# A change to a kernel

A Trainium2 kernel in Tile for eight cores. Each change is traced through the code before it is run; then its result is given, and at the end why.

## The reference

~~~python
import numpy as np
import jax
import jax.numpy as jnp
def _softmax(x, axis=-1):
    return jax.nn.softmax(x, axis=axis)
def _gelu(x):
    return jax.nn.gelu(x, approximate=True)
def _silu(x):
    return jax.nn.silu(x)
def _sigmoid(x):
    return jax.nn.sigmoid(x)
def _layernorm(x, axis=-1, eps=1e-05):
    m = jnp.mean(x, axis=axis, keepdims=True)
    v = jnp.var(x, axis=axis, keepdims=True)
    return (x - m) / jnp.sqrt(v + eps)
def _scatter_add(tgt, idx, src, axis=0):
    return tgt.at[idx].add(src)
def _segment_sum(src, seg, n):
    return jax.ops.segment_sum(src, seg, n)
kernel_name = 'mk_recurrent_d1_jaxref_r8_f07194'
def setup_float32(seed: int=0):
    np.random.seed(seed)
    _w = jnp.asarray
    def _L0_attn_setup():
        import jax, jax.numpy as jnp
        import numpy as np
        key = jax.random.key(0)
        ks = jax.random.split(key, 5)
        B, S, D = (1, 512, 256)
        H, Dh = (16, 128)
        scale = 1.0 / np.sqrt(D).astype(np.float32)
        return {'x': jax.random.normal(ks[0], (B, S, D), dtype=jnp.float32), 'W_K': jax.random.normal(ks[1], (H, Dh, D), dtype=jnp.float32) * scale, 'W_Q': jax.random.normal(ks[2], (H, Dh, D), dtype=jnp.float32) * scale, 'W_V': jax.random.normal(ks[3], (H, Dh, D), dtype=jnp.float32) * scale, 'W_O': jax.random.normal(ks[4], (D, H * Dh), dtype=jnp.float32) * scale}
    _L0_attn_in = _L0_attn_setup()
    def _L0_ffn_setup():
        import jax, jax.numpy as jnp
        import numpy as np
        B_, S, D = (4, 512, 256)
        OUT = 256
        E, R = (8, 16)
        ALPHA = 32.0
        SCALING = ALPHA / R
        key = jax.random.key(0)
        ks = jax.random.split(key, 6)
        x = jax.random.normal(ks[0], (B_, S, D), dtype=jnp.float32)
        W_base = jax.random.normal(ks[1], (OUT, D), dtype=jnp.float32) * D ** (-0.5)
        b_base = jax.random.normal(ks[2], (OUT,), dtype=jnp.float32) * 0.01
        router_W = jax.random.normal(ks[3], (E, D), dtype=jnp.float32) * D ** (-0.5)
        A = jax.random.normal(ks[4], (E, R, D), dtype=jnp.float32) * D ** (-0.5)
        Bw = jax.random.normal(ks[5], (E, OUT, R), dtype=jnp.float32) * 0.02
        return {'x': x, 'W_base': W_base, 'b_base': b_base, 'router_W': router_W, 'A': A, 'Bw': Bw}
    _L0_ffn_in = _L0_ffn_setup()
    _d = {'L0_attn_x': _L0_attn_in['x'], 'L0_attn_W_K': _L0_attn_in['W_K'], 'L0_attn_W_Q': _L0_attn_in['W_Q'], 'L0_attn_W_V': _L0_attn_in['W_V'], 'L0_attn_W_O': _L0_attn_in['W_O'], 'L0_ffn_W_base': _L0_ffn_in['W_base'], 'L0_ffn_b_base': _L0_ffn_in['b_base'], 'L0_ffn_router_W': _L0_ffn_in['router_W'], 'L0_ffn_A': _L0_ffn_in['A'], 'L0_ffn_Bw': _L0_ffn_in['Bw']}
    _x0 = _d['L0_attn_x']
    _d['L0_attn_x'] = jax.random.normal(jax.random.fold_in(jax.random.key(0), 1), (1, 2048, 256), dtype=_x0.dtype)
    del _x0
    return _d
def reference_float32(L0_attn_x, L0_attn_W_K, L0_attn_W_Q, L0_attn_W_V, L0_attn_W_O, L0_ffn_W_base, L0_ffn_b_base, L0_ffn_router_W, L0_ffn_A, L0_ffn_Bw):
    def _L0_attn_ref(x, W_K, W_Q, W_V, W_O):
        import jax, jax.numpy as jnp
        import numpy as np
        b, pos, d_model = x.shape
        d_head = W_K.shape[1]
        k = jnp.einsum('ihd,bpd->biph', W_K, x)
        q = jnp.einsum('ihd,bpd->biph', W_Q, x)
        v = jnp.einsum('ihd,bpd->biph', W_V, x)
        scores = jnp.einsum('biph,biqh->biqp', k, q)
        mask = jnp.tril(jnp.ones((pos, pos), dtype=x.dtype))
        masked = scores * mask - jnp.float32(10000000000.0) * (1.0 - mask)
        attn = jax.nn.softmax(masked / jnp.sqrt(jnp.float32(d_head)), axis=-1)
        z = jnp.einsum('biqp,biph->biqh', attn, v)
        z_flat = jnp.transpose(z, (0, 2, 1, 3)).reshape(b, pos, -1)
        out = jnp.einsum('df,bqf->bqd', W_O, z_flat)
        return out
    def _L0_ffn_ref(x, W_base, b_base, router_W, A, Bw):
        import jax, jax.numpy as jnp
        import numpy as np
        B_, S, D = (4, 512, 256)
        OUT = 256
        E, R = (8, 16)
        ALPHA = 32.0
        SCALING = ALPHA / R
        base_out = jnp.einsum('bsd,od->bso', x, W_base) + b_base
        logits = jnp.einsum('bsd,ed->bse', jax.lax.stop_gradient(x), router_W)
        routing_probs = jax.nn.softmax(logits, axis=-1)
        expert_idx = jnp.argmax(routing_probs, axis=-1)
        onehot = jax.nn.one_hot(expert_idx, E, dtype=x.dtype)
        h = jnp.einsum('bsd,erd->bser', x, A)
        h = h * onehot[..., None]
        delta = jnp.einsum('bser,eor->bso', h, Bw)
        return base_out + delta * SCALING
    x = L0_attn_x
    xn = _layernorm(x, axis=-1)
    s = _L0_attn_ref(xn, L0_attn_W_K, L0_attn_W_Q, L0_attn_W_V, L0_attn_W_O)
    g = _silu(_L0_ffn_ref(xn, L0_ffn_W_base, L0_ffn_b_base, L0_ffn_router_W, L0_ffn_A, L0_ffn_Bw))
    x = x + s * g
    return x
_drawn_inputs = setup_float32
def setup_float32(seed=0):
    import zlib
    import numpy as np
    out = dict(_drawn_inputs(seed))
    spreads = {}
    factors = {'L0_ffn_b_base': 25.325}
    for name, (base, spread) in spreads.items():
        noise = np.random.default_rng([zlib.crc32(name.encode()), seed]).standard_normal(out[name].shape)
        drawn = base * np.exp(spread * noise) if base else spread * noise
        out[name] = jnp.asarray(drawn.astype(out[name].dtype))
    for name, factor in factors.items():
        out[name] = (out[name] * factor).astype(out[name].dtype)
    return out
def setup_inputs():
    return {k: jnp.asarray(v).astype(jnp.bfloat16) for k, v in setup_float32(0).items()}
def reference(**inputs):
    out = reference_float32(**{k: v.astype(jnp.float32) for k, v in inputs.items()})
    return jax.tree.map(lambda v: v.astype(jnp.bfloat16), out)
~~~

## The kernel

This version passes the check below.

~~~python
from collections import deque
from concourse import mybir
import concourse.bass as bass
BF = mybir.dt.bfloat16
F32 = mybir.dt.float32
U32 = mybir.dt.uint32
AF = mybir.ActivationFunctionType
ALU = mybir.AluOpType
ET = mybir.EngineType
GROUPS = [list(range(8))]
EPS = 1e-5
SCALE = 1.0 / float(128.0 ** 0.5)
def input_shard_spec():
    return {}
def kernel(tc, ins, outs):
    nc = tc.nc
    x = ins["L0_attn_x"]
    wq_d, wk_d, wv_d, wo_d = (ins["L0_attn_W_" + n] for n in "QKVO")
    wb_d, bb_d = ins["L0_ffn_W_base"], ins["L0_ffn_b_base"]
    rw_d, a_d, bw_d = ins["L0_ffn_router_W"], ins["L0_ffn_A"], ins["L0_ffn_Bw"]
    out = outs[0]
    pid = nc.sync.partition_id()
    pair = pid // 2
    half = pid % 2
    quad = pid // 4
    quarter = pid % 4
    with (
        tc.sbuf_pool(name="const", bufs=1) as cp,
        tc.sbuf_pool(name="work", bufs=2) as wp,
        tc.sbuf_pool(name="xnp", bufs=4) as xnp,
        tc.sbuf_pool(name="pexp", bufs=8) as pxp,
        tc.psum_pool(name="ps_s", bufs=3) as ps_s,
        tc.psum_pool(name="ps_z", bufs=3) as ps_z,
        tc.psum_pool(name="ps_m", bufs=2) as ps_m,
        tc.manual_schedule(engines={ET.PE, ET.Activation, ET.DVE, ET.Pool, ET.SP}),
    ):
        def S(shape, dt):
            return ps_s.tile(shape, dt, name="s")
        def Z(shape, dt):
            return ps_z.tile(shape, dt, name="z")
        def M(shape, dt):
            return ps_m.tile(shape, dt, name="m")
        xu = []
        for u in range(8):
            t = cp.tile([128, 2, 256], BF, name=f"xu{u}")
            xu.append(t)
        def load_x(eng, u):
            eng.dma_start(out=xu[u][:], in_=x[0, u * 256:(u + 1) * 256, :].rearrange("(t p) d -> p t d", p=128))
        for u in range(4):
            load_x(nc.scalar, u)
        w_sb = {}
        for n, d in (("k", wk_d), ("q", wq_d), ("v", wv_d)):
            t = cp.tile([128, 2, 256], BF, name="w" + n)
            nc.sync.dma_start(out=t[:], in_=d[bass.ds(pid * 2, 2), :, :].rearrange("h p d -> p h d"))
            w_sb[n] = t
        for u in range(4, 8):
            load_x(nc.sync, u)
        xo = cp.tile([128, 4, 256], BF, name="xo")
        nc.sync.dma_start(out=xo[:, 0, :], in_=x[0, bass.ds(pid * 128, 128), :])
        nc.sync.dma_start(out=xo[:, 1, :], in_=x[0, bass.ds(pair * 128 + 1024, 128), :])
        nc.sync.dma_start(out=xo[:, 2, :], in_=x[0, bass.ds(quad * 128 + 1536, 128), :])
        nc.sync.dma_start(out=xo[:, 3, :], in_=x[0, bass.ds(quad * 128 + 1792, 128), :])
        wo_sb = cp.tile([128, 2, 256], BF, name="wo")
        nc.sync.dma_start(out=wo_sb[:], in_=wo_d[:, bass.ds(pid * 256, 256)].rearrange("(b p) f -> p b f", p=128))
        a_sb = cp.tile([128, 256], BF, name="a_sb")
        nc.sync.dma_start(out=a_sb[:], in_=a_d[:, :, :].rearrange("e r d -> (e r) d"))
        rw_sb = cp.tile([8, 256], BF, name="rw_sb")
        nc.sync.dma_start(out=rw_sb[:], in_=rw_d[:, :])
        wb_sb = cp.tile([128, 4, 256], BF, name="wb")
        nc.sync.dma_start(out=wb_sb[:, 0:2, :], in_=wb_d[:, :].rearrange("(b p) d -> p b d", p=128))
        nc.sync.dma_start(out=wb_sb[:, 2, :], in_=wb_d[bass.ds(half * 128, 128), :])
        nc.sync.dma_start(out=wb_sb[0:64, 3, :], in_=wb_d[bass.ds(quarter * 64, 64), :])
        bw_sb = cp.tile([128, 4, 8, 16], BF, name="bw_sb")
        for b in range(2):
            nc.sync.dma_start(out=bw_sb[:, b, :, :], in_=bw_d[:, b * 128:(b + 1) * 128, :].rearrange("e p r -> p e r"))
        nc.sync.dma_start(out=bw_sb[:, 2, :, :], in_=bw_d[:, bass.ds(half * 128, 128), :].rearrange("e p r -> p e r"))
        nc.sync.dma_start(out=bw_sb[0:64, 3, :, :], in_=bw_d[:, bass.ds(quarter * 64, 64), :].rearrange("e p r -> p e r"))
        bb_sb = cp.tile([1, 448], BF, name="bb_sb")
        nc.sync.dma_start(out=bb_sb[:, 0:256], in_=bb_d[:].unsqueeze(0))
        nc.sync.dma_start(out=bb_sb[:, 256:384], in_=bb_d[bass.ds(half * 128, 128)].unsqueeze(0))
        nc.sync.dma_start(out=bb_sb[:, 384:448], in_=bb_d[bass.ds(quarter * 64, 64)].unsqueeze(0))
        xr = cp.tile([128, 256], BF, name="xr")
        nc.sync.dma_start(out=xr[:, 0:128], in_=x[0, bass.ds(pair * 128 + 1024, 128), bass.ds(half * 128, 128)])
        nc.sync.dma_start(out=xr[:, 128:192], in_=x[0, bass.ds(quad * 128 + 1536, 128), bass.ds(quarter * 64, 64)])
        nc.sync.dma_start(out=xr[:, 192:256], in_=x[0, bass.ds(quad * 128 + 1792, 128), bass.ds(quarter * 64, 64)])
        ones_f = cp.tile([128, 512], BF, name="ones_f")
        nc.vector.memset(ones_f[:], 1.0)
        ident = cp.tile([128, 128], BF, name="ident")
        nc.gpsimd.affine_select(out=ident[:], in_=ones_f[:, 0:128], pattern=[[-1, 128]], compare_op=ALU.is_equal, fill=0.0,
                                base=0, channel_multiplier=1)
        mask2 = cp.tile([128, 2, 128], BF, name="mask2")
        for i in range(2):
            nc.gpsimd.affine_select(out=mask2[:, i, :], in_=ones_f[:, 0:128], pattern=[[1, 128]], compare_op=ALU.is_ge,
                                    fill=0.0, base=0, channel_multiplier=-1)
        eps_t = cp.tile([128, 1], F32, name="eps_t")
        nc.vector.memset(eps_t[:], EPS)
        mhalf = cp.tile([128, 8], F32, name="mhalf")
        nc.gpsimd.memset(mhalf[:], -0.5)
        iota8 = cp.tile([128, 8], F32, name="iota8")
        nc.gpsimd.iota(iota8[:], pattern=[[1, 8]], base=0, channel_multiplier=0, allow_small_or_imprecise_dtypes=True)
        warm = Z([128, 512], F32)
        for i in range(8):
            nc.tensor.matmul(warm[:], ones_f[:, 0:128], ones_f[:], start=True, stop=True)
        V = cp.tile([128, 16, 2, 129], BF, name="V")
        nc.vector.memset(V[:, :, :, 128:129], 1.0)
        xnT = cp.tile([128, 2, 2048], BF, name="xnT")
        kT = cp.tile([128, 2, 2048], BF, name="kT")
        qT = cp.tile([128, 2, 2048], BF, name="qT")
        rz_all = cp.tile([128, 32], F32, name="rz_all")
        def acopy(o, i):
            nc.scalar.activation(o, i, AF.Copy)
        def vcopy(o, i):
            nc.vector.tensor_copy(o, i)
        ln = {}
        def ln_alloc(key, n):
            st = wp.tile([128, n, 6], F32, name=f"st{n}")
            mv = cp.tile([128, n, 2], F32, name=f"mv{key}")
            sd = cp.tile([128, n], F32, name=f"sd{key}")
            r = cp.tile([128, n], F32, name=f"rstd{key}")
            ln[key] = (mv, sd, r, st)
        def ln_bn(key, xt, t):
            nc.vector.bn_stats(ln[key][3][:, t, :], xt[:, t, :])
        def ln_aggr(key, n):
            mv, sd, r, st = ln[key]
            for t in range(n):
                nc.vector.bn_aggr(mv[:, t, :], st[:, t, :])
        def ln_sd(key):
            mv, sd, r, st = ln[key]
            nc.scalar.activation(sd[:], mv[:, :, 1], AF.Sqrt, bias=eps_t[:, 0:1])
        def ln_stats(key, xt, n):
            ln_alloc(key, n)
            for t in range(n):
                ln_bn(key, xt, t)
            ln_aggr(key, n)
        def ln_pow(key, n):
            mv, sd, r, st = ln[key]
            nc.gpsimd.tensor_scalar(out=sd[:], in0=mv[:, :, 1], scalar1=EPS, scalar2=None, op0=ALU.add)
            nc.gpsimd.tensor_tensor(out=r[:], in0=sd[:], in1=mhalf[:, 0:n], op=ALU.pow)
        def ln_rstd(key):
            nc.vector.reciprocal(ln[key][2][:], ln[key][1][:])
        xns = {}
        def ln_apply(u, engs):
            mv, _, r, _ = ln[u]
            xns[u] = xnp.tile([128, 2, 256], BF, name="xn")
            for t in range(2):
                e = nc.vector if engs[t] == "v" else nc.gpsimd
                e.tensor_scalar(out=xns[u][:, t, :], in0=xu[u][:, t, :], scalar1=mv[:, t, 0:1], scalar2=r[:, t:t + 1],
                                op0=ALU.subtract, op1=ALU.mult)
        def xpose(u):
            pt = M([128, 2, 256], BF)
            for t in range(2):
                for kb in range(2):
                    nc.tensor.transpose(pt[:, kb, t * 128:(t + 1) * 128], xns[u][:, t, kb * 128:(kb + 1) * 128], ident[:])
            acopy(xnT[:, :, u * 256:(u + 1) * 256], pt[:])
        wT = {}
        def wxpose(n, ev):
            pt = S([128, 2, 2, 128], BF)
            for kb in range(2):
                for h in range(2):
                    nc.tensor.transpose(pt[:, kb, h, :], w_sb[n][:, h, kb * 128:(kb + 1) * 128], ident[:])
            t = cp.tile([128, 2, 2, 128], BF, name="wT" + n)
            ev(t[:], pt[:])
            wT[n] = t
        def proj_kq(u, n, pool=None):
            us = slice(u * 256, (u + 1) * 256)
            pp = (pool or M)([128, 2, 256], F32)
            for h in range(2):
                for kb in range(2):
                    nc.tensor.matmul(pp[:, h, :], wT[n][:, kb, h, :], xnT[:, kb, us], start=(h == 0 and kb == 0),
                                     stop=(h == 1 and kb == 1), skip_group_check=True)
            ev = vcopy if (n == "q" and u >= 1) else acopy
            ev((kT if n == "k" else qT)[:, :, us], pp[:])
        def proj_v(u, pool=None):
            pp = (pool or M)([128, 2, 2, 128], F32)
            for t in range(2):
                tt = u * 2 + t
                for kb in range(2):
                    nc.tensor.matmul(pp[:, t, :, :], xnT[:, kb, tt * 128:(tt + 1) * 128], wT["v"][:, kb, :, :],
                                     start=(kb == 0 and t == 0), stop=(kb == 1 and t == 1), skip_group_check=True)
            vcopy(V[:, u * 2:u * 2 + 2, :, 0:128], pp[:])
        ln_stats(0, xu[0], 2)
        ln_sd(0)
        ln_alloc(1, 2)
        ln_bn(1, xu[1], 0)
        ln_rstd(0)
        ln_apply(0, "vv")
        ln_bn(1, xu[1], 1)
        ln_aggr(1, 2)
        wxpose("k", acopy)
        ln_sd(1)
        xpose(0)
        wxpose("q", acopy)
        ln_rstd(1)
        ln_apply(1, "vv")
        wxpose("v", vcopy)
        ln_stats(2, xu[2], 2)
        ln_pow(2, 2)
        proj_kq(0, "k", Z)
        xpose(1)
        proj_kq(0, "q", S)
        ln_stats(3, xu[3], 2)
        ln_pow(3, 2)
        proj_v(0, Z)
        ln_apply(2, "vv")
        proj_kq(1, "k", S)
        proj_kq(1, "q", Z)
        xpose(2)
        proj_v(1, S)
        ln_apply(3, "vp")
        xpose(3)
        for u in (4, 5):
            ln_stats(u, xu[u], 2)
            ln_pow(u, 2)
        ln_apply(4, "pp")
        wts = {}
        def t_wo():
            pt = M([128, 2, 256], BF)
            for h in range(2):
                for b in range(2):
                    nc.tensor.transpose(pt[:, h, b * 128:(b + 1) * 128], wo_sb[:, b, h * 128:(h + 1) * 128], ident[:])
            wts["wo"] = cp.tile([128, 2, 256], BF, name="woT")
            vcopy(wts["wo"][:], pt[:])
        def t_wb():
            pt = M([128, 2, 448], BF)
            for kb in range(2):
                for b in range(3):
                    nc.tensor.transpose(pt[:, kb, b * 128:(b + 1) * 128], wb_sb[:, b, kb * 128:(kb + 1) * 128], ident[:])
                nc.tensor.transpose(pt[:, kb, 384:448], wb_sb[0:64, 3, kb * 128:(kb + 1) * 128], ident[0:64, 0:64])
            wts["wb"] = cp.tile([128, 2, 448], BF, name="wbT")
            vcopy(wts["wb"][:], pt[:])
        def t_ar():
            pt = M([128, 2, 136], BF)
            for kb in range(2):
                nc.tensor.transpose(pt[:, kb, 0:128], a_sb[:, kb * 128:(kb + 1) * 128], ident[:])
                nc.tensor.transpose(pt[:, kb, 128:136], rw_sb[:, kb * 128:(kb + 1) * 128], ident[0:8, 0:8])
            wts["ar"] = cp.tile([128, 2, 136], BF, name="arT")
            vcopy(wts["ar"][:], pt[:])
        def t_bw():
            pt = M([128, 448], BF)
            nc.tensor.transpose(pt[:, 384:448], bw_sb[0:64, 3, :, :].rearrange("p e r -> p (e r)"), ident[0:64, 0:64])
            for b in range(3):
                nc.tensor.transpose(pt[:, b * 128:(b + 1) * 128], bw_sb[:, b, :, :].rearrange("p e r -> p (e r)"), ident[:])
            wts["bw"] = cp.tile([128, 448], BF, name="bwT")
            nc.vector.tensor_scalar(out=wts["bw"][:], in0=pt[:], scalar1=2.0, scalar2=None, op0=ALU.mult)
        gates = {}
        xhl = [cp.tile([128, 2, 256], BF, name=f"xhl{i}") for i in range(4)]
        def ffn_x(i):
            mvo, _, ro, _ = ln["o"]
            xf = wp.tile([128, 256], F32, name="xf")
            nc.gpsimd.tensor_scalar(out=xf[:], in0=xo[:, i, :], scalar1=mvo[:, i, 0:1], scalar2=ro[:, i:i + 1],
                                    op0=ALU.subtract, op1=ALU.mult)
            nc.gpsimd.tensor_copy(xhl[i][:, 0, :], xf[:])
            nc.gpsimd.tensor_tensor(out=xhl[i][:, 1, :], in0=xf[:], in1=xhl[i][:, 0, :], op=ALU.subtract)
        COLS = [(0, 256), (256, 128), (384, 64), (384, 64)]
        def ffn_tasks(i):
            st = {"x": xhl[i]}
            c0, n = COLS[i]
            def f1():
                pt = M([128, 2, 2, 128], BF)
                for l in range(2):
                    for kb in range(2):
                        nc.tensor.transpose(pt[:, l, kb, :], st["x"][:, l, kb * 128:(kb + 1) * 128], ident[:])
                st["xT"] = wp.tile([128, 2, 2, 128], BF, name="xoT")
                vcopy(st["xT"][:], pt[:])
            def f2():
                ph = M([128, 136], F32)
                arT, xT = wts["ar"], st["xT"]
                for kb in range(2):
                    nc.tensor.matmul(ph[:], xT[:, 0, kb, :], arT[:, kb, :], start=(kb == 0), stop=False, skip_group_check=True)
                for kb in range(2):
                    nc.tensor.matmul(ph[:, 128:136], xT[:, 1, kb, :], arT[:, kb, 128:136], start=False, stop=(kb == 1),
                                     skip_group_check=True)
                lg = wp.tile([128, 8], F32, name="lg")
                vcopy(lg[:], ph[:, 128:136])
                mx = wp.tile([128, 8], F32, name="mx")
                mi = wp.tile([128, 8], U32, name="mi")
                nc.vector.max_with_indices(mx[:], mi[:], lg[:])
                mif = wp.tile([128, 1], F32, name="mif")
                vcopy(mif[:], mi[:, 0:1])
                oh = wp.tile([128, 8], F32, name="oh")
                nc.vector.tensor_scalar(out=oh[:], in0=iota8[:], scalar1=mif[:, 0:1], scalar2=None, op0=ALU.is_equal)
                st["hm"] = wp.tile([128, 8, 16], BF, name="hm")
                nc.vector.tensor_tensor(out=st["hm"][:], in0=ph[:, 0:128].rearrange("p (e r) -> p e r", r=16),
                                        in1=oh[:].unsqueeze(2).to_broadcast([128, 8, 16]), op=ALU.mult)
            def f3():
                pt = M([128, 128], BF)
                nc.tensor.transpose(pt[:], st["hm"][:].rearrange("p e r -> p (e r)"), ident[:])
                st["hmT"] = wp.tile([128, 128], BF, name="hmT")
                vcopy(st["hmT"][:], pt[:])
            def f4():
                pb = M([128, n], F32)
                for kb in range(2):
                    nc.tensor.matmul(pb[:], st["xT"][:, 0, kb, :], wts["wb"][:, kb, c0:c0 + n], start=(kb == 0), stop=False)
                nc.tensor.matmul(pb[:], ones_f[0:1, 0:128], bb_sb[:, c0:c0 + n], start=False, stop=False)
                nc.tensor.matmul(pb[:], st["hmT"][:], wts["bw"][:, c0:c0 + n], start=False, stop=True)
                th = wp.tile([128, n], F32, name=f"th{n}")
                nc.scalar.activation(th[:], pb[:], AF.Tanh, scale=0.5)
                gates[i] = cp.tile([128, n], F32, name=f"gate{i}")
                nc.vector.scalar_tensor_tensor(out=gates[i][:], in0=th[:], scalar=1.0, in1=pb[:], op0=ALU.add, op1=ALU.mult)
            return [f1, f2, f3, f4]
        PT = [(0, 8), (8, 4), (12, 2), (14, 2)]
        part = [cp.tile([128, n, 256], BF, name=f"part{i}") for i, (_, n) in enumerate(PT)]
        bg = deque()
        cur = [0]
        def later(d, *fns, gap=2):
            base = cur[0] + d
            for i, f in enumerate(fns):
                bg.append((base + i * gap, f))
        def run_bg(limit=1):
            ready = [e for e in bg if e[0] <= cur[0]]
            for e in ready[:limit]:
                bg.remove(e)
                e[1]()
        def scores(s):
            qs, nq, h = s["qs"], s["nq"], s["h"]
            ps = S([128, 512], F32)
            p = pxp.tile([128, 512], BF, name="p")
            tot = 0
            for kt, off, q0 in s["tiles"]:
                n = nq - q0
                tot += n
                nc.tensor.matmul(ps[:, off:off + n], kT[:, h, kt * 128:(kt + 1) * 128], qT[:, h, qs + q0:qs + nq],
                                 start=(off == 0), stop=True, skip_group_check=True)
            nc.scalar.activation(p[:, 0:tot], ps[:, 0:tot], AF.Exp, scale=SCALE)
            s["p"] = p
        def mask(s):
            p = s["p"]
            if s["diag"]:
                w = 128 * len(s["tiles"])
                nc.vector.tensor_tensor(out=p[:, 0:w], in0=p[:, 0:w], in1=mask2[:].rearrange("p a b -> p (a b)")[:, 0:w],
                                        op=ALU.mult)
        zt = {}
        started = set()
        def av(s):
            qs, nq, h, p = s["qs"], s["nq"], s["h"], s["p"]
            for zi in range(nq // 256):
                key = (qs, h, zi)
                if s["first"]:
                    zt[key] = Z([128, 2, 129], F32)
                z = zt[key]
                todo = [(kt, off, q0, j) for kt, off, q0 in s["tiles"] for j in (2 * zi, 2 * zi + 1) if j * 128 >= q0]
                for i, (kt, off, q0, j) in enumerate(todo):
                    st = key not in started
                    started.add(key)
                    o = off + j * 128 - q0
                    nc.tensor.matmul(z[:, j % 2, :], p[:, o:o + 128], V[:, kt, h, :], start=st,
                                     stop=(s["last"] and i == len(todo) - 1), skip_group_check=True)
                if s["last"]:
                    norm(qs, h, zi)
            if s["last"]:
                d = [(lambda: zxpose(qs, nq, h))]
                if h == 1:
                    d += [(lambda zi=zi: oproj(qs, zi)) for zi in range(nq // 256)]
                if s["final"]:
                    for f in d:
                        f()
                else:
                    later(3, *d)
                if h == 1:
                    i = {512: 0, 1024: 1, 1536: 2}.get(qs)
                    if i is not None:
                        later(8, lambda: reduce_scatter(i))
                        later((24, 20, 14)[i], lambda: gate_out(i))
        zns, zTs = {}, {}
        def norm(qs, h, zi):
            z = zt[(qs, h, zi)]
            col = h * 16 + qs // 128 + 2 * zi
            if zi == 0:
                zns[(qs, h)] = wp.tile([128, 4, 128], BF, name="zn")
            rz = rz_all[:, col:col + 2]
            nc.vector.reciprocal(rz, z[:, :, 128])
            nc.vector.tensor_tensor(out=zns[(qs, h)][:, 2 * zi:2 * zi + 2, :], in0=z[:, :, 0:128],
                                    in1=rz.unsqueeze(2).to_broadcast([128, 2, 128]), op=ALU.mult)
        def zxpose(qs, nq, h):
            pt = M([128, 4, 128], BF)
            for j in range(nq // 128):
                nc.tensor.transpose(pt[:, j, :], zns[(qs, h)][:, j, :], ident[:])
            if h == 0:
                zTs[qs] = wp.tile([128, 2, 512], BF, name="zT")
            if qs == 1792 and h == 1:
                vcopy(zTs[qs][:, h, 0:128], pt[:, 0, :])
                acopy(zTs[qs][:, h, 128:256], pt[:, 1, :])
            else:
                vcopy(zTs[qs][:, h, 0:nq], pt[:].rearrange("p a b -> p (a b)")[:, 0:nq])
        def oproj(qs, zi):
            po = M([128, 2, 256], F32)
            for j2 in range(2):
                j = zi * 2 + j2
                for hh in range(2):
                    nc.tensor.matmul(po[:, j2, :], zTs[qs][:, hh, j * 128:(j + 1) * 128], wts["wo"][:, hh, :],
                                     start=(j2 == 0 and hh == 0), stop=(j2 == 1 and hh == 1), skip_group_check=True)
            t = qs // 128 + 2 * zi
            i = sum(t >= t0 for t0, _ in PT) - 1
            dst = part[i][:, t - PT[i][0]:t - PT[i][0] + 2, :]
            if qs == 1792:
                vcopy(dst[:, 0, :], po[:, 0, :])
                acopy(dst[:, 1, :], po[:, 1, :])
            else:
                vcopy(dst, po[:])
        srs = {}
        def by_rank(i):
            n = COLS[i][1]
            return part[i][:] if i == 0 else part[i][:].rearrange("p t (f d) -> p (t f) d", d=n)
        def reduce_scatter(i):
            sr = cp.tile([128, COLS[i][1]], BF, name=f"sr{i}")
            with tc.collective(replica_groups=GROUPS, shared_outs=[sr[:]], shared_ins=[part[i][:]], sems=1) as cc:
                (recv,) = cc.sems
                inc = cc.remote_dma_broadcast_einops(sr[:], by_rank(i), remote_sem=recv, reduce="R p S q -> S p q", op=ALU.add)
                cc.wait_inc(recv, inc, acquire=[sr[:]], acquire_for_writing=[part[i][:]])
            srs[i] = sr
        def alltoall(i):
            n = COLS[i][1]
            al = cp.tile([128, 8, n], BF, name="al")
            with tc.collective(replica_groups=GROUPS, shared_outs=[al[:]], sems=1) as cc:
                (recv,) = cc.sems
                inc = cc.remote_dma_broadcast_einops(al[:], by_rank(i), remote_sem=recv, rearrange="R p S q -> S p R q")
                cc.wait_inc(recv, inc, acquire=[al[:]])
            ps = M([128, n], F32)
            for r in range(8):
                nc.tensor.matmul(ps[:], ident[:], al[:, r, :], start=(r == 0), stop=(r == 7))
            srs[i] = ps
        def gate_out(i):
            n = COLS[i][1]
            sg = cp.tile([128, n], F32, name=f"sg{i}")
            nc.vector.scalar_tensor_tensor(out=sg[:], in0=srs[i][:], scalar=0.5, in1=gates[i][:], op0=ALU.mult, op1=ALU.mult)
            og = cp.tile([128, n], BF, name=f"og{i}")
            xres = (xo[:, 0, :], xr[:, 0:128], xr[:, 128:192], xr[:, 192:256])[i]
            nc.vector.tensor_tensor(out=og[:], in0=sg[:], in1=xres, op=ALU.add)
            ev = cp.tile([128, 8, n], BF, name=f"ev{i}")
            with tc.collective(replica_groups=GROUPS, shared_outs=[ev[:]], sems=1) as cc:
                (recv,) = cc.sems
                inc = cc.remote_dma_broadcast_einops(ev[:], og[:], remote_sem=recv, repeat="R p q -> S p R q")
                cc.wait_inc(recv, inc, acquire=[ev[:]])
            t0, nt = PT[i]
            nc.sync.dma_start(out=out[0, t0 * 128:(t0 + nt) * 128, :].rearrange("(t p) d -> p t d", p=128),
                              in_=ev[:].rearrange("p r q -> p (r q)").rearrange("p (t d) -> p t d", d=256))
        def block_steps(qs, nq):
            k0 = qs // 128
            if nq == 512:
                dg = [[(k0, 0, 0)], [(k0 + 3, 0, 384), (k0 + 1, 128, 128)], [(k0 + 2, 0, 256)]]
                full = [[(k, 0, 0)] for k in range(k0)]
            else:
                dg = [[(k0 + 1, 0, 128), (k0, 128, 0)]]
                full = [[(k, 0, 0), (k + 1, 256, 0)] for k in range(0, k0, 2)]
            lst = [(t, False) for t in full[:2]] + [(t, True) for t in dg] + [(t, False) for t in full[2:]]
            res = []
            for h in range(2):
                for i, (t, dd) in enumerate(lst):
                    last = i == len(lst) - 1
                    res.append(dict(qs=qs, nq=nq, h=h, tiles=t, diag=dd, first=(i == 0), last=last,
                                    final=(last and qs == 1792 and h == 1)))
            return res
        order = [s for qs, nq in ((0, 512), (512, 512), (1024, 512), (1536, 256), (1792, 256)) for s in block_steps(qs, nq)]
        emitted = [0, 0]
        def emit_scores(n):
            while emitted[0] < min(n, len(order)):
                scores(order[emitted[0]])
                emitted[0] += 1
        def emit_masks(n):
            while emitted[1] < min(n, len(order)):
                mask(order[emitted[1]])
                emitted[1] += 1
        def ln_late(u):
            ln_stats(u, xu[u], 2)
            ln_pow(u, 2)
            ln_apply(u, "pp")
        def ln_own():
            ln_stats("o", xo, 4)
            ln_pow("o", 4)
            for i in range(4):
                ffn_x(i)
        pinned = {}
        def pin(step, f, *args):
            pinned.setdefault(step, []).append((f, args))
        pin(0, proj_kq, 2, "q")
        pin(1, proj_kq, 3, "q")
        pin(2, proj_kq, 2, "k")
        pin(3, proj_kq, 3, "k")
        pin(4, proj_v, 2)
        pin(5, proj_v, 3)
        pin(5, ln_apply, 5, "pp")
        pin(6, xpose, 4)
        pin(7, ln_late, 6)
        pin(8, proj_kq, 4, "q")
        pin(10, xpose, 5)
        pin(11, ln_late, 7)
        pin(12, proj_kq, 5, "q")
        pin(13, proj_kq, 4, "k")
        pin(14, proj_kq, 5, "k")
        pin(15, ln_own)
        pin(16, proj_v, 4)
        pin(17, proj_v, 5)
        pin(20, xpose, 6)
        pin(22, proj_kq, 6, "q")
        pin(24, xpose, 7)
        pin(25, proj_v, 6)
        pin(28, proj_kq, 6, "k")
        pin(30, proj_kq, 7, "q")
        pin(31, proj_v, 7)
        pin(33, proj_kq, 7, "k")
        later(7, t_wo)
        later(20, t_wb, t_ar, t_bw)
        for i, d in enumerate((27, 37, 47, 54)):
            later(d, *ffn_tasks(i), gap=2)
        for i, s in enumerate(order):
            cur[0] = i
            emit_scores(i + 4)
            emit_masks(i + 3)
            av(s)
            for f, args in pinned.get(i, ()):
                f(*args)
            run_bg(1)
        while bg:
            cur[0] += 1
            run_bg(1)
        alltoall(3)
        gate_out(3)
~~~

## The check

Each version is built for the chip and then run in the instruction-level simulator with its race detector on. The run must end, and the outputs must be finite and agree with the reference within bounds. A version can fail by a data race, a semaphore race, a deadlock, NaN or inf, wrong values, a read of memory that it has not written, or a refusal by the build. The simulator fills memory that was never written with NaN and refuses most reads of bytes that still belong to an earlier tile. Tile gives a tile its slot at its first write; tiles of one tag take their slots in the order in which the code first writes them, while other ready work may be reordered; a deadlock over slots is found when the kernel is built. The race detector takes semaphore waits and drains, with what follows from them, as order. Queue order serves between TensorE's matmuls and transposes, except in the row-tile case below; on another engine it does not order a compute instruction's write after an earlier compute instruction's read, whatever the distance. It also counts as data races, when nothing orders them, two engines on one PSUM bank and 32-partition quadrant, reads included; two matmuls from different row tiles of one tiling mode into one bank and quadrant; and two Pool instructions in which different Q7 cores both read or both write the same 16 partitions, the cores being counted from each operand's start partition. A wait on an engine's compute instruction covers its earlier compute instructions. Most reads of SBUF or PSUM bytes last written under another tensor's name are refused, padding included.

## Change 1, to the kernel above

~~~diff
--- before.py
+++ after.py
@@ -124,9 +124,6 @@
             mv, sd, r, st = ln[key]
             for t in range(n):
                 nc.vector.bn_aggr(mv[:, t, :], st[:, t, :])
-        def ln_sd(key):
-            mv, sd, r, st = ln[key]
-            nc.scalar.activation(sd[:], mv[:, :, 1], AF.Sqrt, bias=eps_t[:, 0:1])
         def ln_stats(key, xt, n):
             ln_alloc(key, n)
             for t in range(n):
@@ -136,8 +133,6 @@
             mv, sd, r, st = ln[key]
             nc.gpsimd.tensor_scalar(out=sd[:], in0=mv[:, :, 1], scalar1=EPS, scalar2=None, op0=ALU.add)
             nc.gpsimd.tensor_tensor(out=r[:], in0=sd[:], in1=mhalf[:, 0:n], op=ALU.pow)
-        def ln_rstd(key):
-            nc.vector.reciprocal(ln[key][2][:], ln[key][1][:])
         xns = {}
         def ln_apply(u, engs):
             mv, _, r, _ = ln[u]
@@ -168,7 +163,7 @@
                 for kb in range(2):
                     nc.tensor.matmul(pp[:, h, :], wT[n][:, kb, h, :], xnT[:, kb, us], start=(h == 0 and kb == 0),
                                      stop=(h == 1 and kb == 1), skip_group_check=True)
-            ev = vcopy if (n == "q" and u >= 1) else acopy
+            ev = vcopy if (n == "q" and u >= 2) else acopy
             ev((kT if n == "k" else qT)[:, :, us], pp[:])
         def proj_v(u, pool=None):
             pp = (pool or M)([128, 2, 2, 128], F32)
@@ -179,39 +174,15 @@
                                      start=(kb == 0 and t == 0), stop=(kb == 1 and t == 1), skip_group_check=True)
             vcopy(V[:, u * 2:u * 2 + 2, :, 0:128], pp[:])
         ln_stats(0, xu[0], 2)
-        ln_sd(0)
-        ln_alloc(1, 2)
-        ln_bn(1, xu[1], 0)
-        ln_rstd(0)
+        ln_pow(0, 2)
+        ln_stats(1, xu[1], 2)
+        ln_pow(1, 2)
         ln_apply(0, "vv")
-        ln_bn(1, xu[1], 1)
-        ln_aggr(1, 2)
         wxpose("k", acopy)
-        ln_sd(1)
         xpose(0)
         wxpose("q", acopy)
-        ln_rstd(1)
         ln_apply(1, "vv")
         wxpose("v", vcopy)
-        ln_stats(2, xu[2], 2)
-        ln_pow(2, 2)
-        proj_kq(0, "k", Z)
-        xpose(1)
-        proj_kq(0, "q", S)
-        ln_stats(3, xu[3], 2)
-        ln_pow(3, 2)
-        proj_v(0, Z)
-        ln_apply(2, "vv")
-        proj_kq(1, "k", S)
-        proj_kq(1, "q", Z)
-        xpose(2)
-        proj_v(1, S)
-        ln_apply(3, "vp")
-        xpose(3)
-        for u in (4, 5):
-            ln_stats(u, xu[u], 2)
-            ln_pow(u, 2)
-        ln_apply(4, "pp")
         wts = {}
         def t_wo():
             pt = M([128, 2, 256], BF)
@@ -460,10 +431,10 @@
             while emitted[1] < min(n, len(order)):
                 mask(order[emitted[1]])
                 emitted[1] += 1
-        def ln_late(u):
+        def ln_late(u, engs="pp"):
             ln_stats(u, xu[u], 2)
             ln_pow(u, 2)
-            ln_apply(u, "pp")
+            ln_apply(u, engs)
         def ln_own():
             ln_stats("o", xo, 4)
             ln_pow("o", 4)
@@ -472,41 +443,59 @@
         pinned = {}
         def pin(step, f, *args):
             pinned.setdefault(step, []).append((f, args))
+        ln_stats(2, xu[2], 2)
+        ln_pow(2, 2)
+        proj_kq(0, "k", Z)
+        xpose(1)
+        proj_kq(0, "q", S)
+        proj_v(0, Z)
+        ln_stats(3, xu[3], 2)
+        ln_pow(3, 2)
+        proj_kq(1, "k", S)
+        ln_apply(2, "vv")
+        proj_kq(1, "q", Z)
+        proj_v(1, S)
+        ln_apply(3, "vv")
+        emit_scores(3)
+        xpose(2)
+        ln_late(4)
+        pin(0, xpose, 3)
         pin(0, proj_kq, 2, "q")
-        pin(1, proj_kq, 3, "q")
-        pin(2, proj_kq, 2, "k")
-        pin(3, proj_kq, 3, "k")
-        pin(4, proj_v, 2)
-        pin(5, proj_v, 3)
-        pin(5, ln_apply, 5, "pp")
-        pin(6, xpose, 4)
-        pin(7, ln_late, 6)
-        pin(8, proj_kq, 4, "q")
-        pin(10, xpose, 5)
-        pin(11, ln_late, 7)
+        pin(1, ln_late, 5)
+        pin(2, proj_kq, 3, "q")
+        pin(3, proj_kq, 2, "k")
+        pin(4, proj_kq, 3, "k")
+        pin(4, ln_late, 6)
+        pin(5, proj_v, 2)
+        pin(6, proj_v, 3)
+        pin(7, xpose, 4)
+        pin(7, ln_late, 7)
+        pin(9, xpose, 5)
+        pin(10, proj_kq, 4, "q")
         pin(12, proj_kq, 5, "q")
         pin(13, proj_kq, 4, "k")
+        pin(13, ln_own)
         pin(14, proj_kq, 5, "k")
-        pin(15, ln_own)
         pin(16, proj_v, 4)
-        pin(17, proj_v, 5)
-        pin(20, xpose, 6)
-        pin(22, proj_kq, 6, "q")
-        pin(24, xpose, 7)
+        pin(17, xpose, 6)
+        pin(18, proj_v, 5)
+        pin(21, proj_kq, 6, "q")
+        pin(22, xpose, 7)
         pin(25, proj_v, 6)
-        pin(28, proj_kq, 6, "k")
-        pin(30, proj_kq, 7, "q")
+        pin(27, proj_kq, 6, "k")
+        pin(29, proj_kq, 7, "q")
         pin(31, proj_v, 7)
         pin(33, proj_kq, 7, "k")
         later(7, t_wo)
         later(20, t_wb, t_ar, t_bw)
-        for i, d in enumerate((27, 37, 47, 54)):
-            later(d, *ffn_tasks(i), gap=2)
+        for i, d in enumerate((28, 38, 46, 54)):
+            for k, f in enumerate(ffn_tasks(i)):
+                later(d + (0, 3, 7, 9)[k], f)
         for i, s in enumerate(order):
             cur[0] = i
             emit_scores(i + 4)
+            av(s)
             emit_masks(i + 3)
-            av(s)
             for f, args in pinned.get(i, ()):
                 f(*args)
             run_bg(1)
~~~

### Trace

1. Hunks in order.
 - `ln_sd` and `ln_rstd` are deleted, which removes the Sqrt activation and the DVE reciprocal on tiles `sd`, `rstd`.
 - `proj_kq` evacuates q of u=1 by `acopy` instead of `vcopy`.
 - The prologue uses `ln_pow` for u=0 and u=1. The rest of it moves down past the definitions.
 - `ln_late` gains `engs`.
 - The moved prologue adds `emit_scores(3)`, moves `xpose(3)` to pin 0, and turns units 4 and 5 into `ln_late`.
 - The pins are renumbered.
 - The ffn tasks are placed at offsets 0, 3, 7, 9 from 28, 38, 46, 54.
 - In the main loop `av(s)` now stands before `emit_masks(i + 3)`.

2. Deleted helpers. Does any caller remain? The calls `ln_sd(0)`, `ln_sd(1)`, `ln_rstd(0)`, `ln_rstd(1)` go in the same diff, and no other is printed. `ln_pow(0, 2)` writes `sd` and then `r` on Pool, from `mv` (bn_aggr) and `mhalf`, which has its memset earlier. All of them are SBUF operands starting at partition 0, so each Q7 core stays on its own 16 partitions. `ln_apply(0, "vv")` reads `r` after that Pool write, and Tile supplies the wait. DVE waits for Pool, and Pool waits only for earlier DVE work and its own earlier work, so there is no cycle.

3. The q evacuation. ACT reads PSUM fp32 and writes bf16 to SBUF `qT`, which is legal. One tile, one reader.

4. Moved prologue: are all names defined before use? It stands after `emit_scores`, `ln_late` and `pin`, and `order`, `emitted` precede it. Data: `proj_kq(0,..)` needs `xpose(0)` and `wT`, which stand earlier; u=1 needs `xpose(1)`, just above. `emit_scores(3)` issues order[0..2], whose tiles are (0,0,0), then (3,0,384),(1,128,128), then (2,0,256). These need kT and qT columns 0..511, that is u=0 and u=1, all projected. They take three S slots. The fourth score, at i=0, waits for exp of the first, already earlier in the ACT queue.

5. `xn` slots, bufs=4. xn4 (`ln_late(4)`) takes xn0's slot, read by `xpose(0)`. xn5 (pin 1) follows `xpose(1)`. xn6 (pin 4) follows `xpose(2)`. xn7 (pin 7) takes xn3's slot, read by `xpose(3)` at pin 0. Every releasing reader is issued earlier, so no slot cycle arises here.

6. Pins against use. Blocks are 3+3 steps (0..5), 7+7 (6..19), 11+11 (20..41), 7+7 (42..55), 8+8 (56..71).
 - Score 6 is emitted at i=3 and needs q of u=2,3: pins 0 and 2.
 - Score 8 (kt 4) is emitted at i=4; k of u=2 is at pin 3. Score 9 (kt 7, 5) is emitted at i=5; k of u=3 is at pin 4.
 - av(8) and av(9) need V of u=2,3: pins 5 and 6.
 - Score 20 at i=16 needs q of u=4,5: pins 10 and 12. Scores 22, 23 at i=18, 19 need k: pins 13 and 14. V: 16 and 18, before av(22).
 - Score 42 at i=38 needs q of u=6 (21), its diagonal k (27) and V (25). Block 1792 starts at i=52; all of u=7 is done by 33.
 Transposes at 7, 9, 17, 22 precede their projections. Every read has an earlier writer.

7. Background queue, one task per step, list order first. Could `gate_out(0)` at 19+24=43 come before `gates[0]`? f4 of task 0 is at 28+9=37 and precedes it. `gate_out(1)` at 61 follows f4 at 47, and `gate_out(2)` at 69 follows f4 at 55. `ln_own` at pin 13 writes `xhl` before f1 at 28. Around 46 to 47, f1 of task 2 runs before f4 of task 1: two `xoT` tiles live, with two slots. At 54, f1 of task 3 takes task 1's slot, already read at 47. For the final block, `zxpose(1792, 256, 0)` is ready at 66. The backlog walk gives 61 f3, 62 gate 1, 63 f4, 64 reduce 2, 66 this one, so `zTs[1792]` exists at step 71. Reduce-scatter 0 is ready at 27, behind both oprojs of 512 in the list.

8. The main loop: is each p masked before `av` reads it? The lines now run `emit_scores(i + 4)`, `av(s)`, `emit_masks(i + 3)`.
 - i=0: scores 0..3 are issued, then `av(order[0])` runs. `emitted[1]` is 0, and no `emit_masks` call stands before the loop. Masks 0, 1, 2 are issued only afterwards.
 - i=1: av(1) finds its mask done at i=0; mask 3 follows.
 - i=9 (a diagonal step): mask 9 was issued at i=7. In general step i≥1 is masked by iteration i-2 at the latest, or i=0 for steps 1 and 2.
 - i=71: masked long before.
 So only step 0 is wrong, and step 0 is diagonal: for qs=0, `full` is empty and the list starts with `[(k0, 0, 0)]`, flagged True.

9. Does some dependency restore the order? `av(0)` reads `p[:, 0:128]` in a matmul. The `mask(0)` in-place write comes later in program order, so Tile records write-after-read and makes DVE wait for the matmul. This is a well-ordered wrong sequence: no race, no deadlock. p is fully written by Exp over 512 columns, so nothing unwritten is read either.

10. Consequence. In z for head h=0 of each core, queries 0..127 sum over all keys 0..127 rather than keys up to their own. The ones column of V is summed likewise, so `norm` gives a proper softmax over 128 keys: finite, but non-causal. Eight of sixteen heads are hit (h=0 on every core); head 1's first diagonal is step 3, masked at i=1. Query 0 should return v of key 0 alone, with entries of order one; it gets an average over 128 keys in half the heads. With W_O summing 2048 features at scale 1/16, s in that row shifts by roughly 2, against x of order one and a gate of a few tenths to one. The error shrinks down the rows, but the first tens of rows of `out` stay off by tenths. bf16 rounding is far smaller.

11. Remaining place: p slots. bufs=8 with at most four scores ahead; p0's last access is now `mask(0)` at i=0, well before score 8 reuses the slot at i=4. No hang there.

12. Weighing. Scheduling, slots, pins and background order trace clean. The one fault is certain on every schedule: `av(order[0])` precedes `mask(order[0])`, so the causal mask is missing for queries 0..127 in half the heads. The forecast is a run that ends with finite outputs that disagree with the reference; the residual doubt is how loose the bounds are over 128 of 2048 rows.

Verdict before the run: it gives wrong values (chance of passing: 4 in 100).

### Result

The version gave wrong values.

~~~text
AssertionError: relative error 1.306140e-01 > 2e-2
assert 0.13061404627066284 < 0.02
~~~

## Trying a fix

Step 8 of the trace already found the fault: `av(order[0])` runs before any mask is issued. Steps 9 and 10 explain why the run ends finite with relative error 0.1306 against 0.02. A repair has to issue mask 0 before the loop; priming it beside `emit_scores(3)` keeps the new loop order.

~~~diff
--- before.py
+++ after.py
@@ -458,4 +458,5 @@
         ln_apply(3, "vv")
         emit_scores(3)
+        emit_masks(1)
         xpose(2)
         ln_late(4)
~~~

Mask 0 now precedes `av(order[0])`. The loop issues masks 1 and 2 after it at i=0 and stays two steps ahead, so every `av` reads a masked `p`. The early DVE mask waits only for exp 0, whose inputs come from earlier work, so no cycle or extra slot arises. Score, key, value and gate positions recount as steps 6 and 7 have them. The doubt is a second numeric fault or race hidden behind the large error. Chance of passing: 94 in 100.

The patched version passed the check.

The pass confirms that priming mask 0 cures the fault; the patched version was not run on a chip. Masks 1 and 2 stay below `av(order[0])`, so only step 0 gives up the new order. "A repair has to issue mask 0 before the loop" is too strict: `emit_masks(i + 3)` put back above `av(s)` would mask step 0 too, but would take back the new loop order. "waits only for exp 0" leaves out an operand: `mask(0)` also reads `mask2`, written on Pool, but above `ln_pow(0)`, for which DVE has already waited at `ln_apply(0, "vv")`. "as steps 6 and 7 have them" overlooks that step 6 names most score emissions one step early.

## Why change 1 failed

Tile orders conflicting accesses as the code writes them, so an in-place mask must be written above its reader. Before the change, `emit_masks(i + 3)` stood above `av(s)` and masked steps 0 to 2 at i=0; that line alone protected step 0. A chip would follow the same order and give the same wrong rows; no chip run is shown.

The trace in hindsight. Step 8 decided it, with step 9 closing the race reading.

Step 6 is false in most emission steps: after `emit_scores(3)`, `emit_scores(i + 4)` first issues score i+3 at step i. "Score 8 (kt 4) is emitted at i=4" should be 5, score 9 at 6, "Score 20 at i=16" 17, scores 22 and 23 at 19 and 20, "Score 42 at i=38" 39, and block 1792 "starts at i=52" 53. Score 6 at i=3 is right. The pins still come earlier.

Step 11 is false likewise: "score 8 reuses the slot at i=4" should be i=5, still after `mask(0)`.

In step 8 "i=71: masked long before" is loose: `mask(order[71])` is called at i=69, and it does nothing, since step 71 is not diagonal.

The shift of roughly 2 and "off by tenths" in step 10 are estimates; the result settles that the bound is exceeded, about 6.5 times.

To carry over. When a loop's look-ahead producer is moved below its consumer, run the first trip by hand: each in-place step, the first included, must be written above the consumer of the same item, before the loop where the loop body comes too late, since ordered accesses in the wrong sequence raise no race.
